# A change to a kernel

A Trainium2 kernel in raw Bass. Each change is traced through the code before it is run; then its result is given, and at the end why.

## The inputs

From the reference program:

~~~python
kernel_name = 'mk_xattn_ffn_d1_seqx_r8_581a45'
~~~

The reference program's inputs, by name, type and shape:

~~~text
x: float32 [16, 128, 256]
ctx_2048: float32 [16, 128, 256]
L0_xattn_theta_w: float32 [64, 128]
L0_xattn_theta_b: float32 [64]
L0_xattn_phi_w: float32 [64, 128]
L0_xattn_phi_b: float32 [64]
L0_xattn_g_w: float32 [64, 128]
L0_xattn_g_b: float32 [64]
L0_xattn_ln_gamma: float32 [64, 256]
L0_xattn_ln_beta: float32 [64, 256]
L0_xattn_out_w: float32 [128, 64]
L0_xattn_out_b: float32 [128]
L0_ffn_Wg: float32 [16, 256]
L0_ffn_W1: float32 [16, 176, 256]
L0_ffn_W3: float32 [16, 176, 256]
L0_ffn_W2: float32 [16, 256, 176]
L0_ffn_Ws1: float32 [352, 256]
L0_ffn_Ws3: float32 [352, 256]
L0_ffn_Ws2: float32 [256, 352]
~~~

## The kernel

This version passes the check below. Parts that the changes do not touch are left out, as marked.

~~~python
from contextlib import ExitStack
import numpy as np
import concourse.bass as bass
from concourse import mybir
ALU = mybir.AluOpType
ACT = mybir.ActivationFunctionType
AX = mybir.AxisListType
F32 = mybir.dt.float32
F16 = mybir.dt.float16
I32 = mybir.dt.int32
U32 = mybir.dt.uint32
P = 128
B = 16
T = 256
L = 64
NE = 16
NU = NE + 2
NF = 176
FA, FB = P, NF - P
FZ = P - 2 * FB
NG = 4
TOPG = 2
TOPK = 4
EPS = 1e-5
WS = 64.0
REGION = B * P + P
NT = (B * P * TOPK + NE * (P - 1)) // P + 1
NT += -NT % 8
SLOTS = NE * REGION
UP1 = 2 * NF
W13 = 2 * 2 * UP1
W2 = 2 * 2 * T
WU = W13 + W2
WH = WU // 2
ROW32 = T + 2 * NE
ROW = 2 * ROW32
TOKENS = B * P
COLS = {}
# ... lines 39 to 44 left out
NCOLS = _at
SMALL = COLS["outw"][1] - COLS["thw"][0]
def build(nc, x, ctx_in, params, halves, w_in, out):
    scatter_rows = nc.dram_tensor("slot_rows", (SLOTS + P + 1, ROW32), F32, kind="Internal").ap()
    ranked = nc.dram_tensor("ranked", ((TOPK + 1) * TOKENS + P, T), F32, kind="Internal").ap()
    with ExitStack() as stack:
        def sb(name, shape, dt=F32):
            return stack.enter_context(nc.sbuf_tensor(name, shape, dt))
        def sem(name):
            return stack.enter_context(nc.semaphore(name))
        def span(at, n):
            return slice(at, at + n) if isinstance(at, int) else bass.ds(at, n)
        def wait(eng, s, n):
            if not isinstance(n, int) or n > 0:
                eng.wait_ge(s, n)
        def own_wait(eng):
            eng.nop(nofuse=True)
# ... lines 62 to 64 left out
        def c(name, rows=P):
            a, b = COLS[name]
            return par[0:rows, a:b]
        small_at = COLS["thw"][0]
        def small(name, part, rows=P):
            a, b = COLS[name]
            return small16[0:rows, part, a - small_at:b - small_at]
# ... lines 72 to 74 left out
        rows_all = rows32[:, :].bitcast(F16)
        def tails(of, n):
            return of.rearrange("p (b c) -> p b c", c=ROW32)[:, :, T:ROW32].rearrange("p b (e two) -> p b e two", two=2)[:, :, :, n]
        xT_all = sb("xT_all", [P, B * 4 * P], F16)
# ... lines 79 to 106 left out
        Q = 4
# ... lines 108 to 141 left out
        before = sb("before", [P, NE])
# ... lines 143 to 152 left out
        silu = sb("silu", [P, 2, NF])
        hid = sb("hid", [P, 2, NF])
        hh = sb("hh", [P, 2, 2 * NF], F16)
        hT = sb("hT", [P, 2, 3 * P], F16)
        RING = 4
        YR = 4
        MR = 8
        _at = [0]
        def reuse(n):
            _at[0] += n
            assert _at[0] <= B * T
            return ctx_all[:, _at[0] - n:_at[0]]
        meta = reuse(MR * 2)
        xT = reuse(MR * 2 * P).bitcast(F16).rearrange("p (j k t) -> p j k t", j=MR, k=4)
        y_sb = reuse(YR * T).rearrange("p (j c) -> p j c", j=YR)
        CB = 4
        def part(n, k):
            at = 2 * WU + (n * TOPK + k) * 2 * CB * T
            return w[:, at:at + 2 * CB * T].bitcast(F32)
        def pair(m):
            return meta[:, 2 * m:2 * m + 1], meta[:, 2 * m + 1:2 * m + 2].bitcast(U32)
        bank = [stack.enter_context(nc.psum_tensor(f"bank{i}", [P, 512], F32)) for i in range(8)]
        TP, GP, SP_, PT, TS, HO, XB, LB = [b[:, :] for b in bank]
# ... lines 176 to 187 left out
                 "rank one_hot weights_set slots slots_by_rank slots_sum dest_set sel_ready pre_mm pre_read "
                 "slot_ready scattered zero_set counts_ready "
                 "table_v tab_set tab_mm table_ready tails_in out_written acc_v meta_set").split()
        S = {n: sem(n) for n in names}
        part_in = [sem(f"part_in{n}") for n in range(B // CB)]
        acc_done = sem("acc_done")
        FFN = "xt_mm xt_ready up_mm silu_ready h_ready hhi_ready hlo_ready ht_mm hT_ready dn_mm y_ready".split()
        SH = {n: sem(f"sh_{n}") for n in FFN}
        EX = {n: sem(f"ex_{n}") for n in FFN}
        LAG = {"hlo_ready": 3, "hT_ready": 4}
        RS = {n: [sem(f"ex_{n}{m}") for m in range(RING)] for n in LAG}
        def ring_count(name, t, rel=None):
            if isinstance(t, int):
                return 16 * (t // RING + 1) + (16 if t % RING >= RING - LAG[name] else 0)
            m = rel % RING
            return 4 * (t - m) + 16 + (16 if m >= RING - LAG[name] else 0)
        y_out = [sem(f"y_out{m}") for m in range(YR)]
        xt_in = [sem(f"xt_in{m}") for m in range(MR)]
        meta_in = [sem(f"meta_in{m}") for m in range(RING)]
        FIRST = 8
        STEPS = B + 5
        B1 = 11
        S_UNROLL = 5
        POOL_LAG = 11
        PACED = 10
        AFTER_COUNT = 5
        R1_WAITS = {0: 1, 4: 2, 7: 4}
        def pipeline(eng, step, shared_step, between=None):
            between = between or (lambda stage, n: None)
            for s in range(FIRST):
                step(s, s % 4)
# ... lines 219 to 226 left out
        def shared_units(eng, shared_step, first, last, unroll, between):
            for b in range(first, first + unroll):
                for u in range(2):
                    shared_step(b, u, first, last)
                    between("S", 2 * b + u)
            if first + unroll < last:
                with eng.Fori(first + unroll, last) as b:
                    for u in range(2):
                        shared_step(b, u, first, last)
            for u in range(2):
                shared_step(last, u, first, last)
                between("S", 2 * last + u)
        def tile(s, v, lag, part, count=B):
            if not isinstance(s, int) or 0 <= s - lag < count:
                part(s - lag, (v - lag) % 4)
        def group(s, v, lag, part):
            if (v - lag) % 4 == 0 and (not isinstance(s, int) or 0 <= s - lag < B - 4):
                part(s - lag)
        LONG = 3 * MR
        assert (NT - 2 * RING) % LONG == 0 and NT % MR == 0 and 2 * RING == MR
        def expert_pipeline(eng, step, lags=3, body=MR):
            for s in range(2 * RING):
                step(s, s, None)
            with eng.Fori(2 * RING, NT - body + 1, body) as i:
                for v in range(body):
                    if v % RING == 0:
                        r = eng.snap(4 * (i + v) + 16)
                    step(i + v, v, r)
            for s in range(NT, NT + lags):
                step(s, s % MR + MR, None)
        def load_four(eng, ap, top):
            _, values = nc.values_load_multi_w_load_instructions(
                ap, engines=(eng.engine,), min_val=0, max_val=top,
                skip_runtime_bounds_check_because="made on the chip from counts of tokens, within the bounds for any input")
            return values
        class TileValues:
            def __init__(self, eng, table, top):
                self.eng, self.table, self.top, self.of = eng, table, top, {}
            def load(self, t, at):
                self.of.update(zip(range(at, at + 4), load_four(self.eng, self.table[0:1, span(t, 4)], self.top)))
        def has(s, lag):
            return not isinstance(s, int) or 0 <= s - lag < NT
        def shared(n, lag, first, last):
            return not isinstance(n, int) or 2 * first <= n - lag < 2 * last
        U, H, Y = [TP, GP], [SP_, PT], [TS, HO, XB, LB]
        X16 = [b.bitcast(F16)[:, 0:4 * P] for b in (XB, LB)]
        H16 = [h.bitcast(F16)[:, 0:3 * P] for h in H]
        block = stack.enter_context(nc.Block())
        @block.sync
        def _(sp):
            xv = x.rearrange("b p t -> p b t")
            cv = ctx_in.rearrange("b p t -> p b t")
            x3 = x_all[:, :].rearrange("p (b t) -> p b t", t=T)
            c3 = ctx_all[:, :].rearrange("p (b t) -> p b t", t=T)
            sp.dma_start(x3[:, 0:4, :], xv[:, 0:4, :]).then_inc(x_in[0], 16)
            sp.dma_start(par[:, :], params).then_inc(par_in, 16)
            sp.dma_start(c3[:, 0:4, :], cv[:, 0:4, :]).then_inc(ctx_in_s[0], 16)
            sp.dma_start(hal[:, :], halves).then_inc(par_in, 16)
            for n in range(1, 4):
                sp.dma_start(x3[:, 4 * n:4 * n + 4, :], xv[:, 4 * n:4 * n + 4, :]).then_inc(x_in[n], 16)
                if n == 1:
                    sp.dma_start(c3[:, 4:B, :], cv[:, 4:B, :]).then_inc(ctx_in_s[1], 16)
            def load_weights(e, j):
                wait(sp, S["wl_ready"], e - 1)
                sp.dma_start(wst[:, j, :], w_in[span(e, 1), :, :].rearrange("a p f -> (a p) f")).then_inc(wst_in[j], 16)
            for e in range(2):
                load_weights(e, e)
            with sp.Fori(2, NU - 1, 2) as e:
                load_weights(e, 0)
                load_weights(e + 1, 1)
            sp.wait_ge(S["zero_set"], 1)
            sp.dma_start(scatter_rows[SLOTS:SLOTS + P, :], pad_rows[:, :]).then_inc(S["tails_in"], 16)
            sp.wait_ge(S["counts_ready"], 1)
            for e in range(0, NE, 4):
                counts = load_four(sp, cnt_i[0:1, e:e + 4], TOKENS)
                for j in range(4):
                    sp.dma_start(scatter_rows[bass.ds(counts[j] + (e + j) * REGION, P), :], pad_rows[:, :]).then_inc(S["tails_in"], 16)
            sp.wait_ge(S["tails_in"], 16 * (NE + 1))
            sp.wait_ge(S["scattered"], 16 * B * TOPK)
            sp.wait_ge(S["table_ready"], 1)
            def load_tile(t, m, r):
                if not isinstance(t, int) or t >= MR:
                    sp.wait_ge(EX["up_mm"], t - MR + 1)
                sp.dma_start_transpose(xT[:, m, :, :], scatter_rows[bass.ds(r, P), 0:T].bitcast(F16)).then_inc(xt_in[m], 16)
            for t in range(MR):
                if t % 4 == 0:
                    first = load_four(sp, row_i[:, t:t + 4], SLOTS)
                load_tile(t, t, first[t % 4])
            with sp.Fori(MR, NT - MR + 1, MR) as t:
                for m in range(MR):
                    if m % 4 == 0:
                        first = load_four(sp, row_i[:, span(t + m, 4)], SLOTS)
                    load_tile(t + m, m, first[m % 4])
            for m in range(YR):
                sp.wait_ge(y_out[m], 16 * NT // YR)
            rv = ranked[TOKENS:(TOPK + 1) * TOKENS, :].rearrange("(k b p) t -> k p b t", k=TOPK, p=P)
            ov = out.rearrange("b p t -> p b t")
            for n in range(B // CB):
                for k in range(TOPK):
                    sp.dma_start(part(n, k).rearrange("p (b t) -> p b t", t=T), rv[k][:, CB * n:CB * n + CB, :]).then_inc(part_in[n], 16)
            for n in range(B // CB):
                sp.wait_ge(acc_done, n + 1)
                sp.dma_start(ov[:, CB * n:CB * n + CB, :],
                             x_all[:, CB * n * T:CB * (n + 1) * T].rearrange("p (b t) -> p b t", t=T)).then_inc(S["out_written"], 16)
            sp.wait_ge(S["out_written"], 16 * B // CB)
        @block.scalar
        def _(act):
            A = nc.scalar.activation
            act.wait_ge(par_in, 32)
            def weights_high(s, u):
                j = u % 2
                act.wait_ge(wst_in[j], 8 * s + 16 - 8 * j)
                A(w[:, span(s * WU, WH)], wst[:, j, :], ACT.Copy, scale=WS).then_inc(S["wh_ready"], 1)
            def theta_phi(b, u):
                j = u % 2
                act.wait_ge(S["th_mm"], b + 1)
                act.wait_ge(S["ph_mm"], b + 1)
                wait(act, S["s_mm"], b - 1)
                A(th[:, j, :], TP[0:L, 0:T], ACT.Identity, bias=c("thb", L))
                A(ph[:, j, :], TP[0:L, T:2 * T], ACT.Identity, bias=c("phb", L), scale=1 / WS).then_inc(S["thph_ready"], 1)
            def exps(b, u):
                j = u % 2
# ... lines 349 to 355 left out
            def copy_pT(b, u):
                j = u % 2
                act.wait_ge(S["pt_mm"], b + 1)
                wait(act, S["t_mm"], b - 1)
                A(pT[:, j, :], PT, ACT.Copy).then_inc(S["pt_ready"], 1)
            def relu(b, u):
                j = u % 2
                act.wait_ge(S["ht_mm"], b + 1)
                wait(act, S["o_mm"], b - 1)
                A(hr16[0:L, j, 0, :], HO[0:L, 0:T], ACT.Relu).then_inc(S["hr_ready"], 1)
            def high(b, u):
                j = u % 2
                act.wait_ge(S["xn2_ready"], b + 1)
                A(rows_all[:, span(b * ROW, T)], xn2[:, j, :], ACT.Copy).then_inc(S["hi_ready"], 1)
            def normalise(b, u):
                xs = x_all[:, span(b * T, T)]
# ... lines 372 to 376 left out
                own_wait(act)
                A(xn16[:, u % 2, 0, :], xs, ACT.Identity, scale=by, bias=off).then_inc(S["xhi_ready"], 1)
                wait(act, S["xlo_ready"], b - 1)
                own_wait(act)
                A(xn[:, u % 2, :], xs, ACT.Identity, scale=by, bias=off).then_inc(S["xn_ready"], 1)
            def copy_xT(b, u):
                act.wait_ge(S["xt_mm"], b + 1)
                A(xT_all[:, span(b * 4 * P, 4 * P)], XB16, ACT.Copy).then_inc(S["xt_ready"], 1)
            def route_exp(b0):
                act.wait_ge(S["route_z"], b0 + 4)
                A(qe[:, :], qz[:, :], ACT.Exp).then_inc(S["route_e"], 4)
            def step(s, v):
                tile(s, v, 2, exps)
                tile(s, v, 5, copy_xT)
                tile(s, v, 1, theta_phi)
                tile(s, v, 2, copy_pT)
                tile(s, v, 3, relu)
                tile(s, v, 4, high)
                tile(s, v, 0, normalise)
                tile(s, v, 2, weights_high, count=NU)
                group(s, v, 8, route_exp)
            def gate(G, n, j):
                act.wait_ge(G["up_mm"], n + 1)
                A(silu[:, j, :], U[j][:, 0:NF], ACT.Silu, scale=1 / WS).then_inc(G["silu_ready"], 1)
            def hidden_high(G, n, j):
                act.wait_ge(G["h_ready"], n + 1)
                wait(act, G["ht_mm"], n - 1)
                A(hh[:, j, 0:NF], hid[:, j, :], ACT.Copy).then_inc(G["hhi_ready"], 1)
            def sstep(b, u, first, last):
                n = 2 * b + u
                if shared(n, 0, first, last):
                    gate(SH, n, u)
                if shared(n, 1, first, last):
                    act.wait_ge(SH["ht_mm"], n)
                    wait(act, SH["dn_mm"], n - 2)
                    A(hT[:, 1 - u, :], H16[1 - u], ACT.Copy).then_inc(SH["hT_ready"], 1)
                if shared(n, 0, first, last):
                    hidden_high(SH, n, u)
            def between(stage, n):
                if stage == "R":
                    route_exp(B - Q)
            pipeline(act, step, sstep, between)
            flat = scatter_rows.rearrange("r c -> (r c)")
            pairs = TileValues(act, pair_i, SLOTS * ROW32 + T + 2 * NE)
            def load_pair(step_v):
                m = step_v % MR
                at = flat[bass.ds(pairs.of[step_v], P * ROW32)].rearrange("(p c) -> p c", c=ROW32)
                act.dma_start(meta[:, 2 * m:2 * m + 2], at[:, 0:2]).then_inc(meta_in[m % RING], 16)
            def estep(s, step_v, r):
                v = step_v % RING
                k = (v + 1) % 2
                if has(s, 1):
                    gate(EX, s - 1, k)
                if has(s, 4):
                    t = s - 4
                    m = (step_v - 4) % YR
                    wait(act, y_out[m], 4 * (t - m))
                    act.wait_ge(meta_in[m], 4 * (t - m) + 16)
                    act.wait_ge(EX["dn_mm"], t + 1)
                    A(y_sb[:, m, :], Y[m][:, 0:T], ACT.Copy, scale=pair((step_v - 4) % MR)[0]).then_inc(EX["y_ready"], 1)
                if has(s, 0) and step_v % 4 == 0:
                    pairs.load(s, step_v)
                if has(s, 1):
                    hidden_high(EX, s - 1, k)
                if has(s, 0):
                    load_pair(step_v)
            act.wait_ge(S["tails_in"], 16 * (NE + 1))
            act.wait_ge(S["scattered"], 16 * B * TOPK)
            act.wait_ge(S["table_ready"], 1)
            expert_pipeline(act, estep, 4)
            shared_units(act, sstep, B1, B, 1, lambda stage, n: None)
        @block.tensor
        def _(pe):
            mm, tr = nc.tensor.matmul, nc.tensor.transpose
            ident = c("ident")
            pe.wait_ge(par_in, 32)
            pe.wait_ge(S["small_lo"], 1)
            def wparts(to, name, of, rows=P):
                for n, (wpart, part) in enumerate(((0, 0), (0, 1), (1, 0))):
                    i = mm(to, small(name, wpart, rows), of[:, part, :], start=n == 0, stop=n == 2)
                return i
            def theta(b, u):
                if isinstance(b, int) and b in (0, 4):
                    pe.wait_ge(ctx_in_s[b // 4], 16)
                wait(pe, S["thph_ready"], b)
                mm(TP[0:L, 0:T], c("thw"), ctx_all[:, span(b * T, T)], start=True, stop=True).then_inc(S["th_mm"], 1)
            def phi(b, u):
                pe.wait_ge(S["xlo_ready"], b + 1)
                wparts(TP[0:L, T:2 * T], "phw", xn16[:, u % 2, :, :]).then_inc(S["ph_mm"], 1)
            def project_g(b, u):
                pe.wait_ge(S["xlo_ready"], b + 1)
# ... lines 468 to 498 left out
            def mean_all(b, u):
                j = u % 2
                pe.wait_ge(S["tmv_ready"], b + 1)
                mm(TS[:, 2 * L:2 * L + 2], c("mean"), tmv[:, j, :], start=True, stop=True).then_inc(S["st_mm"], 1)
            def transpose_h(b, u):
                j = u % 2
# ... lines 505 to 510 left out
            def project_out(b, u):
                j = u % 2
                pe.wait_ge(S["hrlo_ready"], b + 1)
                wparts(HO[:, T:2 * T], "outw", hr16[:, j, :, :], L + 1).then_inc(S["o_mm"], 1)
            def transpose_rows(b, u):
                pe.wait_ge(S["lo_ready"], b + 1)
                wait(pe, S["xt_ready"], b)
                for k in range(4):
                    i = tr(XB16[:, k * P:(k + 1) * P], rows_all[:, span(b * ROW + k * P, P)], ident16)
                i.then_inc(S["xt_mm"], 1)
# ... lines 521 to 530 left out
            def count(b0):
                pe.wait_ge(S["sel_ready"], b0 + 4)
                pe.wait_ge(S["lg_ready"], min(b0 + AFTER_COUNT, B) if isinstance(b0, int) else b0 + AFTER_COUNT)
                for u in range(4):
                    for v in range(u + 1):
# ... lines 536 to 540 left out
            def step(s, v):
# ... lines 542 to 552 left out
                tile(s, v, 2, attend)
            def up(done, j, xt, wcol):
                for k in range(2):
                    for wpart, part in ((0, 0), (0, 1), (1, 0)):
                        i = mm(U[j][:, 0:UP1], xt(2 * part + k), w[:, span(wcol + wpart * WH + k * UP1, UP1)],
                               start=k == 0 and (wpart, part) == (0, 0), stop=k == 1 and wpart == 1)
                i.then_inc(done, 1)
            def transpose_hidden(done, j):
                tr(H16[j][:, 0:P], hh[:, j, 0:FA], ident16)
                tr(H16[j][:, P:2 * P], hh[:, j, FA - FZ:NF + FB], ident16)
                tr(H16[j][:, 2 * P:3 * P], hh[:, j, NF + FB:2 * NF], ident16).then_inc(done, 1)
            def down(done, j, y, wcol, start, stop):
                at = wcol + 2 * UP1
                parts = ((0, FA, at), (2, FA, at), (1, P, at + T), (0, FA, at + WH), (1, FZ + FB, at + WH + T))
                for n, (k, rows, col) in enumerate(parts):
                    i = mm(y[:, 0:T], hT[0:rows, j, k * P:(k + 1) * P], w[0:rows, span(col, T)],
                           start=start and n == 0, stop=stop and n == len(parts) - 1)
                i.then_inc(done, 1)
            def sstep(b, u, first, last):
                n = 2 * b + u
                if isinstance(b, int) and b < 2:
                    if n == 0:
                        pe.wait_ge(S["wl_ready"], 2)
                    for name in (("thph_ready",), ("g_ready", "p_ready"), ("pt_ready", "gmv_done"), ())[n]:
                        pe.wait_ge(S[name], B)
                if shared(n, 0, first, last):
                    wait(pe, SH["h_ready"], n - 1)
                    up(SH["up_mm"], u, lambda k: xT_all[:, span((b * 4 + k) * P, P)], u * WU)
                if shared(n, 1, first, last):
                    pe.wait_ge(SH["hlo_ready"], n)
                    wait(pe, SH["hT_ready"], n - 2)
                    transpose_hidden(SH["ht_mm"], 1 - u)
                if shared(n, 2, first, last):
                    if u == 0:
                        wait(pe, SH["y_ready"], b - 1)
                    pe.wait_ge(SH["hT_ready"], n - 1)
                    down(SH["dn_mm"], u, Y[0], u * WU, start=u == 0, stop=u == 1)
            def transpose_table():
                pe.wait_ge(S["tab_set"], 1)
                for n in range(3):
                    i = tr(LB[0:1, 256 + n * NT:256 + (n + 1) * NT], tab[0:NT, n:n + 1], ident[0:NT, 0:NT])
                i.then_inc(S["tab_mm"], 1)
            def between(stage, n):
                if stage == "S" and n == 4:
                    count(B - Q)
                if stage == "S" and n == 7:
                    transpose_table()
            pipeline(pe, step, sstep, between)
            pe.wait_ge(S["table_ready"], 1)
            pe.wait_ge(S["wl_ready"], NU)
            pe.wait_ge(SH["y_ready"], B1)
            for name in ("xr_ready", "xt_ready", "pre_read"):
                pe.wait_ge(S[name], B)
            weights = TileValues(pe, exp_i, (NU - 1) * WU)
            def estep(s, step_v, r):
                v = step_v % RING
                def ready(name, lag):
                    t = s - lag
                    pe.wait_ge(RS[name][(v - lag) % RING], ring_count(name, t) if r is None else r)
                if r is not None and step_v == 0 or r is None and s == NT:
                    weights.load(s - 4, step_v - 4)
                if has(s, 0) and step_v % 4 == 0:
                    weights.load(s, step_v)
                if has(s, 4):
                    ready("hT_ready", 4)
                    down(EX["dn_mm"], v % 2, Y[v], weights.of[step_v - 4], start=True, stop=True)
                if has(s, 3):
                    ready("hlo_ready", 3)
                    transpose_hidden(EX["ht_mm"], 1 - v % 2)
                if has(s, 0):
                    m = step_v % MR
                    pe.wait_ge(xt_in[m], 2 * (s - m) + 16)
                    wait(pe, EX["h_ready"], s - 1)
                    up(EX["up_mm"], v % 2, lambda q: xT[:, m, q, :], weights.of[step_v])
            expert_pipeline(pe, estep, 4, LONG)
            pe.wait_ge(EX["y_ready"], NT)
            shared_units(pe, sstep, B1, B, 1, lambda stage, n: None)
        @block.vector
        def _(dve):
            V = nc.vector
            rows3 = lambda a, n: a[:, :].rearrange("p (q e) -> p q e", e=n)
            def stats1(n):
                dve.wait_ge(x_in[n], 16)
                for b in range(4 * n, 4 * n + 4):
                    V.bn_stats(st1[:, b, :], x_all[:, b * T:(b + 1) * T]).then_inc(S["stat_done"], 1)
                for b in range(4 * n, 4 * n + 4):
                    dve.wait_ge(S["stat_done"], b + 1)
                    V.bn_aggr(mv1[:, b, :], st1[:, b, :]).then_inc(S["aggr_done"], 1)
            V.memset(pad_rows[:, :], 0.0).then_inc(S["meta_set"], 1)
            V.memset(hr16[L:L + 1, :, 0, :], 1.0)
            V.memset(hr16[L:L + 1, :, 1, :], 0.0)
            stats1(0)
            dve.wait_ge(par_in, 32)
            for name, lag in LAG.items():
                for m in range(RING - lag, RING):
                    dve.sem_inc(RS[name][m], 16)
            dve.wait_ge(S["meta_set"], 1)
            V.tensor_copy(tails(pad_rows[:, :].bitcast(I32), 1), c("pad").unsqueeze(2).broadcast_to([P, 1, NE])).then_inc(S["zero_set"], 1)
            small32 = par[:, small_at:small_at + SMALL]
            V.tensor_scalar(small16[:, 0, :], small32, WS, None, ALU.mult).then_inc(S["small_hi"], 1)
            V.tensor_copy(base[:, :], c("base")).then_inc(S["base_set"], 1)
            dve.wait_ge(S["small_hi"], 1)
            V.scalar_tensor_tensor(small16[:, 1, :], small32, WS, small16[:, 0, :], ALU.mult, ALU.subtract).then_inc(S["small_lo"], 1)
            def relu_low(b, u):
                dve.wait_ge(S["hr_ready"], b + 1)
                V.scalar_tensor_tensor(hr16[0:L, u % 2, 1, :], HO[0:L, 0:T], 0.0, hr16[0:L, u % 2, 0, :], ALU.max, ALU.subtract).then_inc(S["hrlo_ready"], 1)
            def values(b, u):
                j = u % 2
                dve.wait_ge(S["g_mm"], b + 1)
                wait(dve, S["t_mm"], b - 1)
                V.scalar_tensor_tensor(g_sb[:, j, :], GP[:, 0:2 * L], 1 / WS, c("gb"), ALU.mult, ALU.add).then_inc(S["g_ready"], 1)
            def row_max(b, u):
                j = u % 2
                dve.wait_ge(S["s_mm"], b + 1)
                wait(dve, S["p_ready"], b - 1)
                V.tensor_reduce(nmax[:, j, :], SP_.rearrange("p (h t) -> p h t", h=2), AX.X, ALU.max, negate=True).then_inc(S["max_ready"], 1)
            def recip(b, u):
                j = u % 2
                dve.wait_ge(S["p_ready"], b + 1)
                V.reciprocal(rsum[:, j, :], psums[:, j, :]).then_inc(S["rs_ready"], 1)
            def attended(b, u):
                j = u % 2
                dve.wait_ge(S["rs_ready"], b + 1)
                dve.wait_ge(S["t_mm"], b + 1)
                V.tensor_tensor(tx[:, j, :].rearrange("p (h l) -> p h l", h=2), TS[:, 0:2 * L].rearrange("p (h l) -> p h l", h=2),
                                rsum[:, j, :].unsqueeze(2).broadcast_to([P, 2, L]), ALU.mult).then_inc(S["tx_ready"], 1)
            def latent_stats(b, u):
                dve.wait_ge(S["tx_ready"], b + 1)
                own_wait(dve)
                V.bn_stats(tst[:, u % 2, :], tx[:, u % 2, :]).then_inc(S["ts_done"], 1)
            def latent_aggr(b, u):
                dve.wait_ge(S["ts_done"], b + 1)
                own_wait(dve)
                V.bn_aggr(tmv[:, u % 2, :], tst[:, u % 2, :]).then_inc(S["ta_done"], 1)
            def latent_moments(b, u):
                j = u % 2
                dve.wait_ge(S["ta_done"], b + 1)
                V.scalar_tensor_tensor(tmv[:, j, 1:2], tmv[:, j, 0:1], tmv[:, j, 0:1], tmv[:, j, 1:2], ALU.mult, ALU.add).then_inc(S["tmv_ready"], 1)
            def latent_all(b, u):
                dve.wait_ge(S["st_mm"], b + 1)
                V.tensor_copy(gmv[:, u % 2, :], TS[:, 2 * L:2 * L + 2]).then_inc(S["gmv_done"], 1)
            def latent_var(b, u):
                j = (u + 1) % 2
                dve.wait_ge(S["gmv_done"], b + 1)
                wait(dve, S["rs_done"], b - 1)
                V.scalar_tensor_tensor(mvar[:, j, 2:3], gmv[:, u % 2, 0:1], gmv[:, u % 2, 0:1], gmv[:, u % 2, 1:2],
                                       ALU.mult, ALU.subtract, reverse1=True).then_inc(S["lvar_ready"], 1)
            def latent_centre(b, u):
                j = u % 2
                V.scalar_tensor_tensor(tx[:, j, :], tx[:, j, :], gmv[:, j, 0:1], c("gamma"), ALU.subtract, ALU.mult).then_inc(S["hc_done"], 1)
            def latent_out(b, u):
                j = u % 2
                dve.wait_ge(S["hc_done"], b + 1)
                dve.wait_ge(S["rs_done"], b + 1)
                wait(dve, S["ht_mm"], b - 1)
                V.scalar_tensor_tensor(hpre[:, j, :], tx[:, j, :], rs[:, 1 - j, 1:2], c("beta"), ALU.mult, ALU.add).then_inc(S["hpre_ready"], 1)
            def residual(b, u):
                dve.wait_ge(S["o_mm"], b + 1)
                dve.wait_ge(S["xc_ready"], b + 1)
                xs = x_all[:, span(b * T, T)]
                V.scalar_tensor_tensor(xs, HO[:, T:2 * T], 1 / WS, xs, ALU.mult, ALU.add).then_inc(S["xr_ready"], 1)
            def stats2(b, u):
                dve.wait_ge(S["xr_ready"], b + 1)
                own_wait(dve)
                V.bn_stats(st2[:, u % 2, :], x_all[:, span(b * T, T)]).then_inc(S["st2_done"], 1)
            def aggr2(b, u):
                dve.wait_ge(S["st2_done"], b + 1)
                wait(dve, S["rs_done"], b)
                own_wait(dve)
                V.bn_aggr(mvar[:, u % 2, 0:2], st2[:, u % 2, :]).then_inc(S["mv2_ready"], 1)
            def normalise2(b, u):
                j = u % 2
                dve.wait_ge(S["rs_done"], b + 2)
                wait(dve, S["lo_ready"], b - 1)
                V.tensor_scalar(xn2[:, j, :], x_all[:, span(b * T, T)], mvar[:, j, 0:1], rs[:, j, 0:1],
                                ALU.subtract, ALU.mult).then_inc(S["xn2_ready"], 1)
            def logits(b, u):
                dve.wait_ge(S["l_mm"], b + 1)
                V.tensor_scalar(lg[:, u * NE:(u + 1) * NE], LB[:, u * NE:(u + 1) * NE], 1 / WS, None, ALU.mult).then_inc(S["lg_ready"], 1)
            def weights_low(s, u):
                j = u % 2
                dve.wait_ge(S["wh_ready"], s + 1)
                V.scalar_tensor_tensor(w[:, span(s * WU + WH, WH)], wst[:, j, :], WS, w[:, span(s * WU, WH)],
                                       ALU.mult, ALU.subtract).then_inc(S["wl_ready"], 1)
            def bc(a, n):
                return a.unsqueeze(2).broadcast_to([P, a.shape[1], n])
            def by_k(a):
                return rows3(a, NE).unsqueeze(2).broadcast_to([P, Q, TOPK, NE])
            def route_max(b0):
                dve.wait_ge(S["lg_ready"], b0 + 4)
                V.tensor_reduce(qm[:, :], rows3(lg, NE), AX.X, ALU.max).then_inc(S["route_max"], 4)
            def route_less_max(b0):
                dve.wait_ge(S["route_max"], b0 + 4)
                V.tensor_tensor(rows3(qz, NE), rows3(lg, NE), bc(qm[:, :], NE), ALU.subtract).then_inc(S["route_z"], 4)
            def route_sum(b0):
                dve.wait_ge(S["route_e"], b0 + 4)
                V.tensor_reduce(qs[:, :], rows3(qe, NE), AX.X, ALU.add).then_inc(S["route_sum"], 4)
            def route_recip(b0):
                dve.wait_ge(S["route_sum"], b0 + 4)
                V.reciprocal(qr[:, :], qs[:, :]).then_inc(S["route_recip"], 4)
            def route_score(b0):
                dve.wait_ge(S["route_recip"], b0 + 4)
                V.tensor_tensor(rows3(score, NE), rows3(qe, NE), bc(qr[:, :], NE), ALU.mult).then_inc(S["route_score"], 4)
            def group_max(b0):
                dve.wait_ge(S["route_score"], b0 + 4)
                V.tensor_reduce(gmax[:, :], rows3(score, NG), AX.X, ALU.max).then_inc(S["group_max"], 4)
# ... lines 759 to 765 left out
            def group_equal(b0):
                e3q = geq[:, :].rearrange("p (q g) -> p q g", q=Q)
                dve.wait_ge(S["group_cmp"], b0 + 4)
                V.tensor_tensor(e3q, e3q, c("lower").unsqueeze(1).broadcast_to([P, Q, NG * NG]), ALU.mult).then_inc(S["group_eq"], 4)
            def group_before(b0):
                dve.wait_ge(S["group_eq"], b0 + 4)
                V.tensor_tensor(gcmp[:, :], gcmp[:, :], geq[:, :], ALU.add).then_inc(S["group_before"], 4)
            def group_rank(b0):
                dve.wait_ge(S["group_before"], b0 + 4)
                V.tensor_reduce(grank[:, :], gcmp[:, :].rearrange("p (g h) -> p g h", h=NG), AX.X, ALU.add).then_inc(S["group_rank"], 4)
            def group_choose(b0):
                dve.wait_ge(S["group_rank"], b0 + 4)
                V.tensor_scalar(gsel[:, :], grank[:, :], float(TOPG), None, ALU.is_lt)
                V.tensor_scalar(gsub[:, :], grank[:, :], float(TOPG), -1.0, ALU.is_lt, ALU.add).then_inc(S["group_chosen"], 4)
            def mask_mult(b0):
                dve.wait_ge(S["group_chosen"], b0 + 4)
                V.tensor_tensor(rows3(masked, NG), rows3(score, NG), bc(gsel[:, :], NG), ALU.mult).then_inc(S["mask_mult"], 4)
            def mask_add(b0):
                dve.wait_ge(S["mask_mult"], b0 + 4)
                V.tensor_tensor(rows3(masked, NG), rows3(masked, NG), bc(gsub[:, :], NG), ALU.add).then_inc(S["masked"], 4)
            def top_values(b0):
                dve.wait_ge(S["masked"], b0 + 4)
                own_wait(dve)
                for q in range(Q):
                    i = V.max(top8[:, 8 * q:8 * q + 8], masked[:, q * NE:(q + 1) * NE])
                i.then_inc(S["top_values"], 4)
            def top_four(b0):
                dve.wait_ge(S["top_values"], b0 + 4)
                V.memset(rows3(top8, 8)[:, :, TOPK:8], -1.0).then_inc(S["top_four"], 4)
            def top_replace(b0):
                dve.wait_ge(S["top_four"], b0 + 4)
                own_wait(dve)
                for q in range(Q):
                    i = V.match_replace(repl[:, q * NE:(q + 1) * NE], top8[:, 8 * q:8 * q + 8], masked[:, q * NE:(q + 1) * NE], -2.0)
                i.then_inc(S["top_replaced"], 4)
            def chosen_diff(b0):
                dve.wait_ge(S["top_replaced"], b0 + 4)
                V.tensor_tensor(repl[:, :], masked[:, :], repl[:, :], ALU.subtract).then_inc(S["chosen_diff"], 4)
            def chosen(b0):
                dve.wait_ge(S["chosen_diff"], b0 + 4)
                V.tensor_scalar(sel16[:, :], repl[:, :], 2.0, None, ALU.is_ge).then_inc(S["sel_ready"], 4)
                V.tensor_scalar(sel[:, :], repl[:, :], 2.0, None, ALU.is_ge).then_inc(S["chosen"], 4)
            def rank_scan(b0):
                dve.wait_ge(S["chosen"], b0 + 4)
                V.tensor_tensor_scan(cum[:, :], c("carry"), sel[:, :], 0.0, ALU.mult, ALU.add).then_inc(S["rank_scan"], 4)
            def rank_mask(b0):
                dve.wait_ge(S["rank_scan"], b0 + 4)
                V.tensor_tensor(cum[:, :], cum[:, :], sel[:, :], ALU.mult).then_inc(S["rank"], 4)
            def rank_one_hot(b0):
                dve.wait_ge(S["rank"], b0 + 4)
                V.tensor_tensor(onek[:, :].rearrange("p (q k e) -> p q k e", q=Q, k=TOPK), by_k(cum),
                                c("rank").rearrange("p (k e) -> p k e", k=TOPK).unsqueeze(1).broadcast_to([P, Q, TOPK, NE]),
                                ALU.is_equal).then_inc(S["one_hot"], 4)
            def token_weights(b0):
                dve.wait_ge(S["chosen"], b0 + 4)
                V.tensor_tensor(tails(rows32[:, :], 0)[:, span(b0, Q), :], rows3(score, NE), rows3(sel, NE), ALU.mult).then_inc(S["weights_set"], 4)
            def destinations(b0):
                dve.wait_ge(S["rank"], b0 + 4)
                V.scalar_tensor_tensor(tails(rows32[:, :].bitcast(I32), 1)[:, span(b0, Q), :], rows3(cum, NE), float(TOKENS),
                                       bc(c("first")[:, span(b0, Q)], NE), ALU.mult, ALU.add).then_inc(S["dest_set"], 4)
            def slots(b0):
# ... lines 827 to 829 left out
                dve.wait_ge(S["slots"], b0 + 4)
                V.tensor_tensor(base[:, :], base[:, :], LB[:, 128:128 + NE], ALU.add).then_inc(S["pre_read"], 4)
            def slots_by_rank(b0):
                dve.wait_ge(S["slots"], b0 + 4)
                dve.wait_ge(S["one_hot"], b0 + 4)
                V.tensor_tensor(onek[:, :].rearrange("p (q k e) -> p q k e", q=Q, k=TOPK),
                                onek[:, :].rearrange("p (q k e) -> p q k e", q=Q, k=TOPK), by_k(slot), ALU.mult).then_inc(S["slots_by_rank"], 4)
            def slots_sum(b0):
                dve.wait_ge(S["slots_by_rank"], b0 + 4)
                V.tensor_reduce(slot_f[:, span(b0 * TOPK, Q * TOPK)], onek[:, :].rearrange("p (q e) -> p q e", e=NE),
                                AX.X, ALU.add).then_inc(S["slots_sum"], 4)
            def slots_out(b0):
                dve.wait_ge(S["slots_sum"], b0 + 4)
                V.tensor_copy(slot_k[:, span(b0 * TOPK, Q * TOPK)], slot_f[:, span(b0 * TOPK, Q * TOPK)]).then_inc(S["slot_ready"], 4)
# ... lines 844 to 880 left out
                tile(s, v, 5, logits)
                group(s, v, 10, slots_out)
                group(s, v, 9, top_values)
                tile(s, v, 2, recip)
                group(s, v, 9, top_four)
                tile(s, v, 3, relu_low)
                group(s, v, 8, route_max)
                group(s, v, 9, top_replace)
                group(s, v, 8, route_less_max)
            def hidden(G, n, j):
                dve.wait_ge(G["silu_ready"], n + 1)
                V.scalar_tensor_tensor(hid[:, j, :], U[j][:, NF:UP1], 1 / WS, silu[:, j, :], ALU.mult, ALU.mult).then_inc(G["h_ready"], 1)
            def hidden_low(G, n, j, done, by):
                dve.wait_ge(G["hhi_ready"], n + 1)
                V.tensor_tensor(hh[:, j, NF:NF + FB], hid[:, j, FA:NF], hh[:, j, FA:NF], ALU.subtract)
                V.tensor_tensor(hh[:, j, NF + FB:2 * NF], hid[:, j, 0:FA], hh[:, j, 0:FA], ALU.subtract).then_inc(done, by)
            tv = [0]
            def link(i):
                tv[0] += 1
                i.then_inc(S["table_v"], 1)
                dve.wait_ge(S["table_v"], tv[0])
            def count_tokens():
                dve.wait_ge(S["pre_read"], B)
                V.tensor_tensor(cnt_i[:, :], base[:, :], c("base"), ALU.subtract).then_inc(S["counts_ready"], 1)
# ... lines 905 to 910 left out
            def tile_expert():
                V.tensor_scalar(full[:, :], ntc[:, :], c("tau"), None, ALU.is_le)
                link(V.scalar_tensor_tensor(before[:, :], ntc[:, :], c("tau"), ntc[:, :], ALU.is_le, ALU.mult))
                V.tensor_reduce(te[:, :], full[:, :], AX.X, ALU.add)
                link(V.tensor_reduce(first_t[:, :], before[:, :], AX.X, ALU.max))
# ... lines 916 to 924 left out
            def tile_table():
                dve.wait_ge(S["tab_mm"], 1)
                V.tensor_copy(tab_i[:, :], LB[0:1, 256:256 + 3 * NT]).then_inc(S["table_ready"], 1)
            b0 = B - Q
            def between(stage, n):
                if stage == "A":
                    if n < 3:
                        stats1(n + 1)
                elif stage == "R":
                    route_max(b0)
                    route_less_max(b0)
                elif n == 0:
                    route_sum(b0)
                    route_recip(b0)
                    route_score(b0)
                    group_max(b0)
                    group_compare(b0)
                elif n == 1:
                    group_equal(b0)
                    group_before(b0)
                    group_rank(b0)
                    group_choose(b0)
                    mask_mult(b0)
                elif n == 2:
                    mask_add(b0)
                    top_values(b0)
                    top_four(b0)
                    top_replace(b0)
                elif n == 3:
                    chosen_diff(b0)
                    chosen(b0)
                    rank_scan(b0)
                    rank_mask(b0)
                    token_weights(b0)
                elif n == 4:
                    destinations(b0)
                    rank_one_hot(b0)
                    slots(b0)
                    count_tokens()
                elif n == 5:
                    slots_by_rank(b0)
                    slots_sum(b0)
                    slots_out(b0)
                elif n == 6:
                    count_tiles()
                    tile_expert()
                    tile_row()
                elif n == 8:
                    tile_table()
            def sstep(b, u, first, last):
                n = 2 * b + u
                if shared(n, 0, first, last):
                    hidden(SH, n, u)
                if isinstance(b, int) and first == 0:
                    between("S", n)
                if shared(n, 0, first, last):
                    hidden_low(SH, n, u, SH["hlo_ready"], 1)
                if u == 1 and shared(n, 2, first, last):
                    dve.wait_ge(SH["dn_mm"], n - 1)
                    xs = x_all[:, span((b - 1) * T, T)]
                    V.scalar_tensor_tensor(xs, Y[0][:, 0:T], 1 / WS, xs, ALU.mult, ALU.add).then_inc(SH["y_ready"], 1)
            pipeline(dve, step, sstep, lambda stage, n: stage in ("A", "R") and between(stage, n))
            def estep(s, step_v, r):
                v = step_v % RING
                k = (v + 1) % 2
                if has(s, 2):
                    hidden_low(EX, s - 2, v % 2, RS["hlo_ready"][(v - 2) % RING], 16)
                if has(s, 3):
                    dve.wait_ge(EX["ht_mm"], s - 2)
                    wait(dve, EX["dn_mm"], s - 4)
                    V.tensor_copy(hT[:, k, :], H16[k]).then_inc(RS["hT_ready"][(v - 3) % RING], 16)
                if has(s, 1):
                    hidden(EX, s - 1, k)
            expert_pipeline(dve, estep)
            def add_part(n, k):
                xs = x_all[:, CB * n * T:CB * (n + 1) * T]
                if k == 0:
                    dve.wait_ge(part_in[n], 16 * TOPK)
                else:
                    dve.wait_ge(S["acc_v"], n * (TOPK - 1) + k)
                V.scalar_tensor_tensor(xs, part(n, k), 1 / WS, xs, ALU.mult, ALU.add).then_inc(*((S["acc_v"], 1) if k < TOPK - 1 else (acc_done, 1)))
            def adds(stage, n):
                if 2 * B1 + 5 <= n < 2 * B:
                    add_part((n - 2 * B1 - 5) // TOPK, (n - 2 * B1 - 5) % TOPK)
            shared_units(dve, sstep, B1, B, B - B1, adds)
            dve.wait_ge(SH["y_ready"], B)
            for n in range(B // CB):
                for k in range(TOPK):
# ... lines 1013 to 1015 left out
        def _(pool):
            G = nc.gpsimd
# ... lines 1018 to 1048 left out
            def normalised_low(b, u):
                pool.wait_ge(S["xn_ready"], b + 1)
                G.tensor_tensor(xn16[:, u % 2, 1, :], xn[:, u % 2, :], xn16[:, u % 2, 0, :], ALU.subtract).then_inc(S["xlo_ready"], 1)
            def low(b, u):
                pool.wait_ge(S["hi_ready"], b + 1)
                G.tensor_tensor(rows_all[:, b * ROW + T:b * ROW + 2 * T], xn2[:, u % 2, :], rows_all[:, b * ROW:b * ROW + T],
                                ALU.subtract).then_inc(S["lo_ready"], 1)
            def scatter_to(k):
                def part(b, u):
                    n = (b - PACED) * TOPK + k - 2
                    if n > 0:
                        pool.wait_ge(SH["up_mm"], min(n, 2 * B1))
                    if u == 0:
                        pool.wait_ge(S["slot_ready"], b + 4)
# ... lines 1063 to 1082 left out
            def place_tile(t, m):
                pool.wait_ge(EX["y_ready"], t + 1)
                own_wait(pool)
                G.indirect_dma_start(ranked, bass.IndirectOffsetOnAxis(ap=pair(m)[1], axis=0),
                                     y_sb[:, m % YR, :], None, bounds_check=(TOPK + 1) * TOKENS - 1, oob_is_err=False).then_inc(y_out[m % YR], 16)
            for t in range(MR):
                place_tile(t, t)
# ... lines 1090 to 1092 left out
def constants():
# ... lines 1094 to 1096 left out
    return {
# ... lines 1098 to 1101 left out
        "carry": tile(np.tile(np.arange(NE) > 0, 4)),
# ... lines 1103 to 1108 left out
def kernel(x, ctx_2048, L0_xattn_theta_w, L0_xattn_theta_b, L0_xattn_phi_w, L0_xattn_phi_b, L0_xattn_g_w,
# ... lines 1110 to 1115 left out
    def rows(a):
        full = np.zeros((P, a.shape[1]), np.float32)
        full[:a.shape[0]] = a
        return full
    latent = lambda a: f(a).T.reshape(2, P, L).transpose(1, 0, 2).reshape(P, 2 * L)
    consts.update({
        "gamma": latent(L0_xattn_ln_gamma), "beta": latent(L0_xattn_ln_beta),
        "gb": np.broadcast_to(np.tile(f(L0_xattn_g_b), 2), (P, 2 * L)),
# ... lines 1124 to 1142 left out
    args = [nc.dram_tensor(n, a.shape, mybir.dt.from_np(a.dtype), kind="ExternalInput").ap() for n, a in arrays.items()]
    out = nc.dram_tensor("out_dram", (B, P, T), F32, kind="ExternalOutput").ap()
# ... lines 1145 to 1148 left out
~~~

## The check

Each version is built for the chip and then run in the instruction-level simulator with its race detector on. The run must end, and the outputs must be finite and agree with the reference within bounds. A version can fail by a data race, a semaphore race, a deadlock, NaN or inf, wrong values, a read of memory that it has not written, or a refusal by the build. The simulator fills memory that was never written with NaN and refuses most reads of bytes that still belong to an earlier tile.

## Change 1, to the kernel above

~~~diff
--- before.py
+++ after.py
@@ -194,13 +194,15 @@
         FFN = "xt_mm xt_ready up_mm silu_ready h_ready hhi_ready hlo_ready ht_mm hT_ready dn_mm y_ready".split()
         SH = {n: sem(f"sh_{n}") for n in FFN}
         EX = {n: sem(f"ex_{n}") for n in FFN}
-        LAG = {"hlo_ready": 3, "hT_ready": 4}
+        LAG = {"hlo_ready": 3, "hT_ready": 5}
         RS = {n: [sem(f"ex_{n}{m}") for m in range(RING)] for n in LAG}
+        def ring_start(name, m):
+            return 16 * ((m + LAG[name]) // RING)
         def ring_count(name, t, rel=None):
             if isinstance(t, int):
-                return 16 * (t // RING + 1) + (16 if t % RING >= RING - LAG[name] else 0)
+                return 16 * (t // RING + 1) + ring_start(name, t % RING)
             m = rel % RING
-            return 4 * (t - m) + 16 + (16 if m >= RING - LAG[name] else 0)
+            return 4 * (t - m) + 16 + ring_start(name, m)
         y_out = [sem(f"y_out{m}") for m in range(YR)]
         xt_in = [sem(f"xt_in{m}") for m in range(MR)]
         meta_in = [sem(f"meta_in{m}") for m in range(RING)]
@@ -268,7 +270,7 @@
             return not isinstance(s, int) or 0 <= s - lag < NT
         def shared(n, lag, first, last):
             return not isinstance(n, int) or 2 * first <= n - lag < 2 * last
-        U, H, Y = [TP, GP], [SP_, PT], [TS, HO, XB, LB]
+        U, H, Y = [TP, GP, XB, LB], [SP_, PT], [TS, HO]
         X16 = [b.bitcast(F16)[:, 0:4 * P] for b in (XB, LB)]
         H16 = [h.bitcast(F16)[:, 0:3 * P] for h in H]
         block = stack.enter_context(nc.Block())
@@ -395,9 +397,9 @@
                 tile(s, v, 0, normalise)
                 tile(s, v, 2, weights_high, count=NU)
                 group(s, v, 8, route_exp)
-            def gate(G, n, j):
+            def gate(G, n, j, m):
                 act.wait_ge(G["up_mm"], n + 1)
-                A(silu[:, j, :], U[j][:, 0:NF], ACT.Silu, scale=1 / WS).then_inc(G["silu_ready"], 1)
+                A(silu[:, j, :], U[m][:, 0:NF], ACT.Silu, scale=1 / WS).then_inc(G["silu_ready"], 1)
             def hidden_high(G, n, j):
                 act.wait_ge(G["h_ready"], n + 1)
                 wait(act, G["ht_mm"], n - 1)
@@ -405,7 +407,7 @@
             def sstep(b, u, first, last):
                 n = 2 * b + u
                 if shared(n, 0, first, last):
-                    gate(SH, n, u)
+                    gate(SH, n, u, u)
                 if shared(n, 1, first, last):
                     act.wait_ge(SH["ht_mm"], n)
                     wait(act, SH["dn_mm"], n - 2)
@@ -426,24 +428,26 @@
                 v = step_v % RING
                 k = (v + 1) % 2
                 if has(s, 1):
-                    gate(EX, s - 1, k)
-                if has(s, 4):
-                    t = s - 4
-                    m = (step_v - 4) % YR
+                    gate(EX, s - 1, k, (v - 1) % RING)
+                if has(s, 5):
+                    t = s - 5
+                    m = (step_v - 5) % YR
                     wait(act, y_out[m], 4 * (t - m))
                     act.wait_ge(meta_in[m], 4 * (t - m) + 16)
                     act.wait_ge(EX["dn_mm"], t + 1)
-                    A(y_sb[:, m, :], Y[m][:, 0:T], ACT.Copy, scale=pair((step_v - 4) % MR)[0]).then_inc(EX["y_ready"], 1)
+                    A(y_sb[:, m, :], Y[m % 2][:, 0:T], ACT.Copy, scale=pair((step_v - 5) % MR)[0]).then_inc(EX["y_ready"], 1)
                 if has(s, 0) and step_v % 4 == 0:
                     pairs.load(s, step_v)
                 if has(s, 1):
                     hidden_high(EX, s - 1, k)
                 if has(s, 0):
+                    if not isinstance(s, int):
+                        act.wait_ge(y_out[v], 4 * (s - MR - v) + 16)
                     load_pair(step_v)
             act.wait_ge(S["tails_in"], 16 * (NE + 1))
             act.wait_ge(S["scattered"], 16 * B * TOPK)
             act.wait_ge(S["table_ready"], 1)
-            expert_pipeline(act, estep, 4)
+            expert_pipeline(act, estep, 5)
             shared_units(act, sstep, B1, B, 1, lambda stage, n: None)
         @block.tensor
         def _(pe):
@@ -610,21 +614,23 @@
                     t = s - lag
                     pe.wait_ge(RS[name][(v - lag) % RING], ring_count(name, t) if r is None else r)
                 if r is not None and step_v == 0 or r is None and s == NT:
+                    weights.load(s - 8, step_v - 8)
                     weights.load(s - 4, step_v - 4)
                 if has(s, 0) and step_v % 4 == 0:
                     weights.load(s, step_v)
-                if has(s, 4):
-                    ready("hT_ready", 4)
-                    down(EX["dn_mm"], v % 2, Y[v], weights.of[step_v - 4], start=True, stop=True)
+                if has(s, 5):
+                    ready("hT_ready", 5)
+                    wait(pe, EX["y_ready"], s - 6)
+                    down(EX["dn_mm"], (v - 5) % 2, Y[(v - 5) % 2], weights.of[step_v - 5], start=True, stop=True)
                 if has(s, 3):
                     ready("hlo_ready", 3)
                     transpose_hidden(EX["ht_mm"], 1 - v % 2)
                 if has(s, 0):
                     m = step_v % MR
                     pe.wait_ge(xt_in[m], 2 * (s - m) + 16)
-                    wait(pe, EX["h_ready"], s - 1)
-                    up(EX["up_mm"], v % 2, lambda q: xT[:, m, q, :], weights.of[step_v])
-            expert_pipeline(pe, estep, 4, LONG)
+                    wait(pe, EX["h_ready"], s - 3)
+                    up(EX["up_mm"], v, lambda q: xT[:, m, q, :], weights.of[step_v])
+            expert_pipeline(pe, estep, 5, LONG)
             pe.wait_ge(EX["y_ready"], NT)
             shared_units(pe, sstep, B1, B, 1, lambda stage, n: None)
         @block.vector
@@ -643,9 +649,10 @@
             V.memset(hr16[L:L + 1, :, 1, :], 0.0)
             stats1(0)
             dve.wait_ge(par_in, 32)
-            for name, lag in LAG.items():
-                for m in range(RING - lag, RING):
-                    dve.sem_inc(RS[name][m], 16)
+            for name in LAG:
+                for m in range(RING):
+                    if ring_start(name, m):
+                        dve.sem_inc(RS[name][m], ring_start(name, m))
             dve.wait_ge(S["meta_set"], 1)
             V.tensor_copy(tails(pad_rows[:, :].bitcast(I32), 1), c("pad").unsqueeze(2).broadcast_to([P, 1, NE])).then_inc(S["zero_set"], 1)
             small32 = par[:, small_at:small_at + SMALL]
@@ -887,9 +894,9 @@
                 group(s, v, 8, route_max)
                 group(s, v, 9, top_replace)
                 group(s, v, 8, route_less_max)
-            def hidden(G, n, j):
+            def hidden(G, n, j, m):
                 dve.wait_ge(G["silu_ready"], n + 1)
-                V.scalar_tensor_tensor(hid[:, j, :], U[j][:, NF:UP1], 1 / WS, silu[:, j, :], ALU.mult, ALU.mult).then_inc(G["h_ready"], 1)
+                V.scalar_tensor_tensor(hid[:, j, :], U[m][:, NF:UP1], 1 / WS, silu[:, j, :], ALU.mult, ALU.mult).then_inc(G["h_ready"], 1)
             def hidden_low(G, n, j, done, by):
                 dve.wait_ge(G["hhi_ready"], n + 1)
                 V.tensor_tensor(hh[:, j, NF:NF + FB], hid[:, j, FA:NF], hh[:, j, FA:NF], ALU.subtract)
@@ -974,7 +981,7 @@
             def sstep(b, u, first, last):
                 n = 2 * b + u
                 if shared(n, 0, first, last):
-                    hidden(SH, n, u)
+                    hidden(SH, n, u, u)
                 if isinstance(b, int) and first == 0:
                     between("S", n)
                 if shared(n, 0, first, last):
@@ -994,7 +1001,7 @@
                     wait(dve, EX["dn_mm"], s - 4)
                     V.tensor_copy(hT[:, k, :], H16[k]).then_inc(RS["hT_ready"][(v - 3) % RING], 16)
                 if has(s, 1):
-                    hidden(EX, s - 1, k)
+                    hidden(EX, s - 1, k, (v - 1) % RING)
             expert_pipeline(dve, estep)
             def add_part(n, k):
                 xs = x_all[:, CB * n * T:CB * (n + 1) * T]
~~~

### Trace

1. Hunks in diff order.
- `LAG["hT_ready"]` 4 to 5; new `ring_start`, used by `ring_count`: semaphores `ex_hT_ready0..3`, `ex_hlo_ready0..3`.
- `U` becomes four banks TP, GP, XB, LB; `Y` shrinks to TS, HO.
- `gate` takes a bank index `m`; the shared step passes `u`, the expert step `(v - 1) % RING`.
- ACT expert step: the y copy moves from lag 4 to lag 5 and reads `Y[m % 2]`; a new `y_out[v]` wait precedes `load_pair` inside the loop; ACT's tail is 5.
- PE expert step: second `weights.load`, `down` at lag 5 with a `y_ready` wait, `up` into `U[v]` with a wait of `h_ready >= s - 3`; tail 5.
- DVE: seeds by `ring_start`; `hidden` takes `m`.

2. Seeds and counts. For hlo, `16 * ((m + 3) // 4)` gives 0, 16, 16, 16, as before. For hT, `16 * ((m + 5) // 4)` gives 16, 16, 16, 32. In the loop, `r = 4 * s0 + 16`, where s0 is a multiple of 4. At v = 0 the tile is s0-5, slot 3: DVE's own increments total 4*s0 - 16, plus 32 gives 4*s0 + 16. At v = 1 the tile is s0-4, slot 0: 4*s0 plus 16, again r. The seeds match.

3. Weights table on PE. NT is 10224 // 128 + 1 = 80, so the loop covers 72 steps in bodies of 24. At `step_v == 0` the loads fill keys -8..-5 and -4..-1; `weights.of[step_v - 5]` first needs -5, which is present. In the tail, step_v is 8..12, keys 0..7 are refilled from NT-8 and NT-4, and 3..7 are used. The first loop trip at s = 8 reads the table from 0, within bounds.

4. U banks: does `up(s)` overwrite live data? `U[v]` last held tile s-4. `wait(pe, EX["h_ready"], s - 3)` covers tiles to s-4, and `hidden` itself follows that tile's silu, so both readers are finished. Each output is 352 fp32 columns of a 512-column bank.

5. Does the looser `up` wait expose `silu`, which still has two slots? `gate(n)` overwrites the slot that `hidden(n-2)` reads. ACT ran `hidden_high(n-1)` in the preceding step, with `act.wait_ge(G["h_ready"], n + 1)` at n-1, that is h_ready >= n. Tile n-2 is covered by that wait instead.

6. XB and LB now receive `up` at steps 2 and 3, earlier than `down` wrote them. Before the pipeline PE waits `table_ready`, then `xr_ready`, `xt_ready` and `pre_read` to B, and `count(B - Q)` waits `lg_ready` to min(17, 16) = 16. These cover the XB copies, the logits, the prefix reads and the table read. The left-out lines are not judged.

7. Y banks. `down(s-5)` overwrites tile s-7. `wait(pe, EX["y_ready"], s - 6)` means tiles 0..s-7 are copied. ACT copies s-7 in its step s-2, which needs only PE step s-2, so no cycle appears. After the pipeline, `EX["y_ready"]` at NT protects TS for the shared units.

8. hT and H16. DVE writes hT for s-3 after `dn_mm >= s - 4`, so tile s-5 is done; PE does `down(s-5)` before `transpose_hidden(s-3)` in the same step, so DVE can advance. H16's former tile s-5 was copied before `ready("hT_ready", 5)` passed. ACT's `hidden_high(s-1)` needs the transpose of s-3, which PE reaches from earlier steps' results. No deadlock is seen.

9. Meta slot reuse, eight slots. `load_pair(s)` overwrites tile s-8, read by the y copy and by `place_tile` as offsets. The new wait is `4 * (s - MR - v) + 16` on `y_out[v]`. At s = 8, v = 0 it is 16, the completion of tile 0's placement. At s = 40 it is 144, nine placements (0, 4, ..., 32). Tile s-4 cannot add to that count yet, because its y copy comes at ACT step s+1. The slot data is protected.

10. Is `meta_in` still one transfer per semaphore? There are four: `load_pair` increments `meta_in[m % RING]`, while the y copy of t = s-5 waits `act.wait_ge(meta_in[m], 4 * (t - m) + 16)`.
- With lag 4, the wait for tile t stood in step t+4, ahead of `load_pair` for tile t+4 at that step's end. The earlier load had landed before the next one on that semaphore was issued.
- With lag 5, the order by hand is: step 0 issues load 0 on `meta_in[0]`; step 4 issues load 4 on `meta_in[0]`, since `load_pair` runs at the end of every step; step 5 waits `meta_in[0] >= 16` for tile 0.
- Up to that point ACT has waited on `up_mm`, `h_ready` and `ht_mm`, but nothing has waited for load 0.

11. Could another line order load 0 before load 4? The new `y_out` wait is skipped for integer s, so it is absent at step 4. `has(s, 5)` is false there, so no `meta_in` wait runs either. In the loop, at s = 12, load 12 waits only for tile 4's placement, while load 8 on `meta_in[0]` is still unconfirmed; tile 8's wait, value 48, comes at step 13. The fault therefore recurs each trip.

12. Does the ACT queue's order rescue it? The Trainium skill's DMA page says that completion is not FIFO per issuing engine, and that with two DMAs in flight on one semaphore a wait for the earlier one can pass on the later one's engine increments. At step 5 a value of 16 can consist partly of load 4's increments while part of load 0 is still missing. `scale=pair(...)[0]` would then read `meta[:, 0:1]` not yet landed, and the pool would use offsets likewise unproved.

13. Remaining places. `xt_in` has eight semaphores and each load waits for `up_mm`, so it stays single. `y_out[m]` gets a new increment only after the y copy has waited for the previous one. `pair((step_v - 5) % MR)` and `Y[m % 2]` name tile s-5 correctly. Every changed PSUM operand is on PE, ACT or DVE, so access is legal.

14. Forecast: banks, seeds and slots close, but moving the y copy one step later leaves two loads in flight on one `meta_in` semaphore. The wait at step 5 can be met by different increments on every run, whatever the timing. The stale meta read is a consequence of that, so a semaphore race should be the first report.

Verdict before the run: it fails with a semaphore race (chance of passing: 10 in 100).

### Result

The version failed with a semaphore race.

~~~text
SemaphoreRace: Activation (I-1134) waits for semaphore $248 meta_in0 >= 16, which can be met by Activation (I-1091) (incremented it to 16) and also by Activation (I-1130) (incremented it to 32): on hardware the wait may pass after either.
~~~

## Trying a fix

Steps 10 and 11 found it: I-1091 is likely load 0, I-1130 load 4, I-1134 the wait in step 5's y copy. Each `meta_in` wait must again precede the next load on its semaphore; a lag-4 wait before `load_pair` needs no further semaphores.

~~~diff
--- before.py
+++ after.py
@@ -434,5 +434,4 @@
                     m = (step_v - 5) % YR
                     wait(act, y_out[m], 4 * (t - m))
-                    act.wait_ge(meta_in[m], 4 * (t - m) + 16)
                     act.wait_ge(EX["dn_mm"], t + 1)
                     A(y_sb[:, m, :], Y[m % 2][:, 0:T], ACT.Copy, scale=pair((step_v - 5) % MR)[0]).then_inc(EX["y_ready"], 1)
@@ -441,4 +440,6 @@
                 if has(s, 1):
                     hidden_high(EX, s - 1, k)
+                if has(s, 4):
+                    act.wait_ge(meta_in[v], 4 * (s - v))
                 if has(s, 0):
                     if not isinstance(s, int):
~~~

At s = 4 the wait is `meta_in[0] >= 16`, before load 4; at s = 12 it is 48, before load 12. Steps NT to NT + 3 cover the last four tiles. Each y copy follows its wait by one step on ACT, and the pool follows `y_ready`. The wait asks only for an earlier load, so no cycle is added. The remaining risk is a hidden second fault in the bank rotation or in the left-out lines. Chance of passing: 84 in 100.

The patched version passed the check.

The run shows the race gone and no second fault that the check sees; the patched version was not run on a chip. It cures the fault: load t+4 now goes out only after ACT has waited for load t, and the y copy stays at lag 5. What it gives up is overlap of loads t and t+4. The try's "must again precede" is stricter than the rule: with the new wait in place the old one could also have stayed in the y copy, because load t+4 is then ordered after the increments of load t that the old wait counts. That form was not run. The change's banks, seeds and slots were checked only together, so none is proven alone.

## Why change 1 failed

The Trainium skill's DMA page gives the rule that decides a chip's case: each participating engine adds its own increment, so with two DMAs in flight on one semaphore the later one's increments can fill the earlier one's count. A chip could thus read a stale `pair(...)[0]` scale or offset; not run. Before the change, the lag of 4 equalled `RING`, and the wait in the y copy stood ahead of the next load on its semaphore.

The trace in hindsight. Step 10 decided it, by placing a second load ahead of the first one's wait; step 11 closed the escape through the `y_out` wait.

Step 13 is false in "each load waits for `up_mm`": the line `if not isinstance(t, int) or t >= MR` leaves loads 0 to 7 without that wait; each of those has its own `xt_in`, so the conclusion holds.

Step 6 declined to judge the left-out lines. The patched version keeps the bank, seed and slot changes, so the simulator accepts what steps 2 to 9 closed.

To carry over. When a pipeline change moves a DMA wait to a later step, compare its new lag with the number of semaphores the DMAs rotate through: here lag 5 against RING = 4, with the load issued at each step's end, left two loads in flight on one semaphore. The later DMA is safe when it is issued after the wait for the earlier one, or after anything else that orders it behind the earlier one's full increment.
